# A change to a kernel

A Trainium2 kernel in raw Bass. Each change is traced through the code before it is run; then its result is given, and at the end why.

## The inputs

From the reference program:

~~~python
kernel_name = 'mk_gnn_resnorm_d4_gnn_r8_887f20'
~~~

The reference program's inputs, by name, type and shape:

~~~text
x: float32 [1250, 1024]
src: int32 [21250]
dst: int32 [21250]
L0_gnn_qmask: float32 [50, 60, 2]
L0_gnn_W1: float32 [1024, 512]
L0_gnn_b1: float32 [512]
L0_gnn_gate_w: float32 [4, 1024, 1]
L0_gnn_gate_b: float32 [4, 1]
L1_gnn_W_self0: float32 [1024, 1024]
L1_gnn_W_neigh0: float32 [1024, 1024]
L1_gnn_b0: float32 [1024]
L1_gnn_W_self1: float32 [1024, 1024]
L1_gnn_W_neigh1: float32 [1024, 1024]
L1_gnn_b1: float32 [1024]
L2_gnn_W: float32 [1024, 1024]
L2_gnn_a: float32 [1, 2048]
L3_gnn_W: float32 [1024, 1024]
L3_gnn_b: float32 [1024]
~~~

## The kernel

This version passes the check below. Parts that the changes do not touch are left out, as marked.

~~~python
import numpy as np
import concourse.bass as bass
from concourse import mybir
from contextlib import ExitStack
from dataclasses import dataclass
from itertools import accumulate
N, D, E = 1250, 1024, 21250
T = 125
NT = N // T
NC = E // T
HW = 512
PER = E // N
MARGIN = 250
RING = 8
BATCH = 10
# ... lines 16 to 21 left out
WIN = [(max(0, (T * c - MARGIN) // PER), min(N - 1, (T * c + T - 1 + MARGIN) // PER)) for c in range(NC)]
SPAN = [[b for b in range(NB) if BLOCK[b][0] <= hi and lo < BLOCK[b][1]] for lo, hi in WIN]
C_FIRST = [min(c for c in range(NC) if b in SPAN[c]) for b in range(NB)]
C_LAST = [max(c for c in range(NC) if b in SPAN[c]) for b in range(NB)]
# ... lines 26 to 28 left out
X_AT = [X_FROM + u * (NC - X_FROM) // X_UNITS for u in range(X_UNITS)]
X_END = [X_AT[8 * n + 7] for n in range(8)]
# ... lines 31 to 41 left out
    def wait_ge(self, sem, v):
        if v > self.seen.get(id(sem), 0):
            self.eng.wait_ge(sem, v)
            self.seen[id(sem)] = v
# ... lines 46 to 68 left out
def numbered(*kinds):
    at = [j for j, job in enumerate(JOBS) if job.kind in kinds]
    return at, {j: i for i, j in enumerate(at)}
# ... lines 72 to 77 left out
for _j, _job in enumerate(JOBS):
    if _job.w >= 0:
        LAST_X[_job.w] = _j
FIRST_X = {h: next(j for j, job in enumerate(JOBS) if job.w == h) for h in LAST_X}
# ... lines 82 to 94 left out
FI = {j: i for i, j in enumerate(FJ)}
PJ = [j for j, job in enumerate(JOBS) if job.kind in ("gate", "att", "kept", "loop") or job.second]
PI = {j: i for i, j in enumerate(PJ)}
J0 = {k: next(j for j, job in enumerate(JOBS) if job.kind == "gate" and job.layer == k) for k in range(4)}
# ... lines 99 to 126 left out
for _j, _job in enumerate(JOBS):
# ... lines 128 to 133 left out
ATT = [_j for _j, _job in enumerate(JOBS) if _job.kind == "att"]
# ... lines 135 to 165 left out
def banks():
    idle, had, held, bank, before = list(range(6)), [None] * 6, {}, {}, {}
    for j, job in enumerate(JOBS):
        if job.kind == "x1":
            b = 4 + j % 2
            bank[j], before[j], had[b] = b, had[b], j
            continue
        b = idle.pop(0)
        bank[j], before[j] = b, had[b]
        had[b] = j
        if job.kind in ("mean", "self"):
# ... lines 177 to 179 left out
            else:
                idle += [bank[other], b] if JOBS[other].kind == "mean" else [b, bank[other]]
                had[bank[other]] = had[b] = j
        else:
            idle.append(b)
    return bank, before
BANK, BEFORE = banks()
PARTNER = {}
for _j, _job in enumerate(JOBS):
    if _job.second:
        PARTNER[_j] = next(i for i, o in enumerate(JOBS) if o.kind in ("mean", "self") and o.kind != _job.kind
                           and (o.d, o.half, o.layer) == (_job.d, _job.half, _job.layer))
W2_AT = {}
for _j, _job in enumerate(JOBS):
    if _job.layer == 1 and _job.half == 0 and (_job.kind == "self" or (_job.kind == "z" and _job.d > 3)):
        W2_AT[_j] = len(W2_AT)
def r_uses():
    of, by, n = {}, {}, 0
    for j, job in enumerate(JOBS):
# ... lines 199 to 210 left out
def tail_groups():
    of, all_ = {}, [6 + i % 2 for i in range(3 * NT + 1)]
    amid = {}
    for j, job in enumerate(JOBS):
# ... lines 215 to 245 left out
STORE = {j: i for i, j in enumerate(STORES)}
def gnn_program(nc, xT, x, es, ed, win, W1, b1, gw, gb, Ws0, Wn0, b0, Ws1, Wn1, bb1, W2, a2, W3, b3, out):
    f32, fr, bf, f16 = mybir.dt.float32, mybir.dt.float32r, mybir.dt.bfloat16, mybir.dt.float16
    i16, i32 = mybir.dt.int16, mybir.dt.int32
# ... lines 250 to 254 left out
    a_d = dram("a_d", (NT, 128, NT * T), i16)
    at_d = dram("at_d", (NT, 128, NT * T), i16)
# ... lines 257 to 270 left out
    with ctx:
        def sb(name, shape, dt, c=None):
            return (c or ctx).enter_context(nc.sbuf_tensor(name, shape, dt))
        def sem(name):
            return ctx.enter_context(nc.semaphore(name))
        te, ve, ac, po, sy = nc.tensor, nc.vector, nc.scalar, nc.gpsimd, nc.sync
# ... lines 277 to 289 left out
        DIS, D3 = DR[:, 0, :], DR[:, 1, :]
        DEGI = sb("DEGI", [T, NT], f32)
        sm = sb("sm", [128, 16], f32)
        flags = sb("flags", [1, 2], i32)
        WC = sb("WC", [128, 2, 8], f32)
        WP = sb("WP", [128, 2, 2, 8], f32)
        GB = sb("GB", [128, 4], f32)
        PQ = [[sb(f"P{i}", [T, NT], f32), sb(f"Q{i}", [T, NT], f32)] for i in range(2)]
        RS = sb("RS", [T, NT], f32)
        st = sb("st", [T, NT, 12], f32)
        mv = sb("mv", [T, NT, 6], f32)
        bank = [ctx.enter_context(nc.psum_tensor(f"bank{i}", [128, HW], f32)) for i in range(8)]
        Zh = sb("Zh", [T, NT, HW], fr)
        Zl = sb("Zl", [T, NT, HW], fr)
        GF = sb("G", [128, NT, HW], f32)
        G = GF[0:T, :, :]
        GW = sb("GW", [128, 2, D], f32)
        B = sb("B", [128, HW], f32)
        GSF = sb("GSF", [128, D], bf)
        GS, GS2 = GSF[0:T, :], GSF[:, 0:HW]
        Mh = [sb("Mh0", [T, NT, T], fr)]
        Ml = [sb("Ml0", [T, NT, T], fr)]
        TF = [sb(f"Tt{i}", [128, NT * T], f32) for i in range(2)]
        Tt = [t[0:T, :].rearrange("p (a c) -> p a c", c=T) for t in TF]
        ArF = [sb(f"Ar{i}", [128, NT, T], i16) for i in range(2)]
        Ar = [t[0:T, :, :] for t in ArF]
        PB = sb("PB", [T, NT, T], f32)
# ... lines 317 to 329 stand in the diff
        AT16 = [sb(f"AT16{i}", [128, NT, T], i16, ca) for i in range(2)]
        A16 = [t[0:T, :, :] for t in AF16]
        ca.close()
        Mh += [sb(f"Mh{i}", [T, NT, T], fr) for i in (1, 2)]
        Ml += [sb(f"Ml{i}", [T, NT, T], fr) for i in (1, 2)]
        RF = [sb(f"R{i}", [128, HW], f32) for i in range(4)]
        UF = [sb(f"U{i}", [128, HW], f32) for i in range(2)]
        R, U = [r[0:T, :] for r in RF], [u[0:T, :] for u in UF]
        XB = sb("XO", [128, 2 * D], f32)
        XF = [XB[:, i * D:(i + 1) * D] for i in range(2)]
        XO = [t[0:T, :] for t in XF]
        T3 = [TF[0][:], TF[1][:], XB[:, 0:NT * T]]
        Tt.append(XB[0:T, 0:NT * T].rearrange("p (a c) -> p a c", c=T))
        XT = sb("XT", [128, 8, T], f32)
        ZA = [(Zh[:, n, :], Zl[:, n, :]) for n in range(NT)]
        ZB = [(wh[n][0:T, :], wl[n][0:T, :]) for n in range(NSLOT)] + [(t[0:T, 0:HW], t[0:T, HW:2 * HW]) for t in XL]
        STG = [ws[0][:], ws[1][:]] + [TF[i // 2][:, (i % 2) * HW:(i % 2) * HW + HW] for i in range(4)] + [u[:] for u in UF] + \
            [GW[:, 1, f * HW:(f + 1) * HW] for f in range(2)]
        d_edge, d_gb, d_b = sem("d_edge"), sem("d_gb"), sem("d_b")
        d_stage = [sem(f"d_stage{i}") for i in range(10)]
        d_xs = [sem(f"d_xs{i}") for i in range(2)]
        d_ar = [sem(f"d_ar{i}") for i in range(2)]
        d_t = [sem(f"d_t{i}") for i in range(2)]
        d_m = [sem(f"d_m{i}") for i in range(3)]
        d_r = [sem(f"d_r{i}") for i in range(4)]
        d_gw = [sem(f"d_gw{i}") for i in range(2)]
        d_yl = [sem(f"d_yl{i}") for i in range(2)]
# ... lines 357 to 363 left out
        s_pad, s_p, s_zz = sem("s_pad"), sem("s_p"), sem("s_zz")
        s_pool0, s_flag, s_a16, s_ok, s_ol, s_ch, s_ev = (sem(n) for n in (
            "s_pool0", "s_flag", "s_a16", "s_ok", "s_ol", "s_ch", "s_ev"))
# ... lines 367 to 408 left out
        def build_over(q):
            q.wait_ge(s_ch, NC)
# ... lines 411 to 437 left out
        def slab_split(q, g):
            if on_pool(g):
                q.wait_ge(s_wlp, pool_slabs(g))
            else:
                q.wait_ge(s_wlv, g + 1 - pool_slabs(g))
        def stage_free(q, g):
# ... lines 444 to 449 left out
            if o is not None:
                slab_split(q, o)
# ... lines 452 to 457 left out
        def h_of(f, d):
            return next(j for j, job in enumerate(JOBS) if job.layer == 1 and job.second and (job.half, job.d) == (f, d))
        def u_free(q, j):
            prev = [o for o in PJ if o < j and (JOBS[o].kind in ("att", "kept", "loop") or JOBS[o].second)]
            if len(prev) < 2:
                for g in range(8, 16):
                    if staging(g) > 5:
                        slab_split(q, g)
# ... lines 466 to 469 left out
        def sync_program(_):
            q = Waiter(sy)
            def stage(g):
                h, k = divmod(g, 8)
                stage_free(q, g)
                sy.dma_start(STG[staging(g)], WHALF[h][k * 128:(k + 1) * 128, :]).then_inc(d_stage[staging(g)], 16)
            def load_bias(src, last):
                if last is not None:
                    q.wait_ge(s_post, PI[last] + 1)
                sy.dma_start(B[:], src.rearrange("(o c) -> o c", o=1).partition_broadcast(128)
                             .rearrange("p o c -> p (o c)")).then_inc(d_b, 16)
            def load_gate(k):
                if k == 1:
                    for g in range(6, 8):
                        slab_split(q, g)
# ... lines 485 to 488 left out
                sy.dma_start(GW[:, k % 2, :], gw[k].rearrange("c o -> o c").partition_broadcast(128)
                             .rearrange("p o c -> p (o c)")).then_inc(d_gw[k % 2], 16)
            def load_r(i, src):
                r_release(q, i - 4)
                sy.dma_start(RF[i % 4][:], src).then_inc(d_r[i % 4], 16)
            def load(j):
                job = JOBS[j]
                if job.kind in ("x1", "z", "self"):
# ... lines 497 to 507 left out
                    sy.dma_start(xs[i % 2][:], src.rearrange("p (k n) -> p k n", k=8)).then_inc(d_xs[i % 2], 16)
# ... lines 509 to 518 left out
                if job.kind == "kept":
                    t_release(q, T_BEFORE[j])
                    m_stored(q, ATT[job.d])
                    sy.dma_start(TF[t_slot(j)][:], m_d[job.d]).then_inc(d_t[t_slot(j)], 16)
# ... lines 523 to 538 left out
                sy.dma_start(ArF[i % 2][:], src).then_inc(d_ar[i % 2], 16)
            def store_left(d):
                q.wait_ge(s_pu, d + 1)
                q.wait_ge(d_ul[d % 2], 16 * (d // 2))
                sy.dma_start(ul_d[d], UF[d % 2][:]).then_inc(d_ul[d % 2], 16)
            def late(j):
                job = JOBS[j]
                if j == LAST_GATE + 2:
                    q.wait_ge(s_post, PI[J0[3]])
                    for i in range(2):
                        sy.dma_start(GW[:, i, :], a2[0:1, i * D:(i + 1) * D].partition_broadcast(128)
                                     .rearrange("p o c -> p (o c)")).then_inc(d_gw[i], 16)
                if j in W2_AT:
# ... lines 552 to 554 left out
                    sy.dma_start(RF[i % 4][:], W2[k * 128:(k + 1) * 128, h * HW:(h + 1) * HW]).then_inc(d_r[i % 4], 16)
                    return
                if j + 2 < NJ and JOBS[j + 2].kind == "att":
                    o = j + 2
                    q.wait_ge(s_mul, e_done(o))
                    sy.dma_start(m_d[JOBS[o].d], T3[t_slot(o)]).then_inc(d_m[JOBS[o].d % 3], 16)
# ... lines 561 to 568 left out
                    if d == 0:
                        store_left(NT - 1)
                    load_r(R_OF[j][0], x[d * T:d * T + 128, HW:D])
                elif job.kind == "gate" and job.layer == 3:
                    q.wait_ge(d_ul[d % 2], 16 * (d // 2 + 1))
                    load_r(R_OF[j][0], ul_d[d])
                elif R_OF[j]:
                    L = {2: 0, 3: 1, 4: 2}[job.layer]
                    x_stored(q, fin_of(L, d))
                    load_r(R_OF[j][0], x_d[L][d][:, f * HW:(f + 1) * HW])
            def result(j):
                if finishes(j) != 3:
                    return
                d, r = JOBS[j].d, R[R_OF[j][0] % 4]
                q.wait_ge(s_xr, d + 1)
                o = out[d * T:(d + 1) * T, HW:D]
                sy.dma_start(o[0:120, :], r[0:120, :]).then_inc(d_or[0], 16)
                sy.dma_start(o[120:T, :], r[120:T, :]).then_inc(d_or[1], 16)
            def store_x1(d):
                q.wait_ge(s_g, d + 1)
                q.wait_ge(d_yl[d % 2], 16 * (d // 2))
                sy.dma_start(yl_d[d], GF[:, d, :]).then_inc(d_yl[d % 2], 16)
            def store_counts(b):
                q.wait_ge(s_a16, b + 1)
                q.wait_ge(d_a[b % 2], 16 * (b // 2))
                sy.dma_start(a_d[b].rearrange("p (a c) -> p a c", c=T), AF16[b % 2][:]).then_inc(d_a[b % 2], 16)
                q.wait_ge(s_te, at_group(b, 2) + 1)
# ... lines 596 to 602 stand in the diff
            load(1)
            sy.dma_start(GB[:], gb.rearrange("k o -> o k").partition_broadcast(128).rearrange("p o k -> p (o k)")) \
                .then_inc(d_gb, 16)
            load_bias(b1, None)
            load_gate(0)
            load_gate(1)
            for b in range(NT):
                if b + 2 < NT:
                    load(b + 2)
                store_counts(b)
                if b == NT - 3:
                    load(J0[0])
                    load(J0[0] + 1)
            for d in range(NT - 1):
                store_x1(d)
            for j in range(NT - 1, NJ + 3):
                if j == J0[3]:
                    build_over(q)
                if j < NJ:
                    late(j)
                if j == J0[0]:
                    store_x1(NT - 1)
                for i in LOAD_AT.get(j, []):
                    if i >= 2:
                        load(i)
                for g in STAGE_AT.get(j, []):
                    stage(g)
# ... lines 630 to 634 left out
        def tensor_program(_):
            q = Waiter(te)
            big = {}
            def x_part(j, k, upper=True):
                job, i = JOBS[j], XI[j]
                o = bank[BANK[j]][0:T, :]
# ... lines 641 to 647 left out
                slab_split(q, g)
                if upper:
                    te.matmul(o, xh[i % 2][:, k, :], wh[s][:], start=(k == 0), stop=False)
                te.matmul(o, xh[i % 2][:, k, :], wl[s][:], start=False, stop=False)
                m = te.matmul(o, xl[i % 2][:, k, :], wh[s][:], start=False, stop=(k == 7))
                if k == 7:
                    m.then_inc(s_mm, 1)
            def x0_upper(k):
                q.wait_ge(s_xh, 1)
                q.wait_ge(s_wh, k + 1)
                te.matmul(bank[BANK[0]][0:T, :], xh[0][:, k, :], wh[k][:], start=(k == 0), stop=False)
# ... lines 659 to 663 left out
            def attention_row(j):
# ... lines 665 to 671 left out
                te.matmul(bank[b][0:T, 0:T], PQ[0][1][:, d:d + 1].to_broadcast([T, T]), ident[0:T, 0:T],
                          start=True, stop=True).then_inc(s_tt, 1)
            def at_part(b, n):
# ... lines 675 to 678 left out
                    q.wait_ge(s_te, i - 1)
                for k in range(u, w):
                    m = te.transpose(bank[6 + i % 2][0:T, (k - u) * T:(k - u + 1) * T], Af[b % 2][:, k, :],
                                     ident[0:T, 0:T])
                m.then_inc(s_tt, 1)
            def rows(i, b, which):
                q.wait_ge(s_q, which.stop)
                for n, d in enumerate(which):
                    m = te.matmul(bank[b][0:T, n * T:(n + 1) * T], PQ[0][0][:, d:d + 1].to_broadcast([T, T]),
                                  ident[0:T, 0:T], start=True, stop=True)
                m.then_inc(s_tt, 1)
            def first_rows():
                q.wait_ge(s_p, 4)
                q.wait_ge(s_te, ROW_GROUP - 1)
                rows(ROW_GROUP, 6 + ROW_GROUP % 2, range(0, 4))
            def zeroed(b, stop):
                w = NT * (BLOCK[b][1] - BLOCK[b][0])
                if b >= 4 and not stop:
                    q.wait_ge(s_ev, b - 3)
                return te.matmul(bank[b % 4][0:T, 0:w], zz[0:T, 0:T], zz[0:T, 0:w], start=not stop, stop=stop)
            def chunk(c):
                lo_, hi_ = WIN[c]
                q.wait_ge(s_ol, c // BATCH + 1)
                q.wait_ge(s_ok, c + 1)
                for b in SPAN[c]:
                    if c == C_FIRST[b] and b >= 4:
# ... lines 705 to 715 stand in the diff
                q.wait_ge(s_flag, 2)
                v = te.value_load(flags[0:1, 0:1], min_val=0, max_val=T)
                before = dict(q.seen)
                with te.If(v < 1):
                    for c in range(NC):
                        chunk(c)
                        if c in X0_AT:
                            x0_upper(X0_AT.index(c))
                        for u in range(X_UNITS):
                            if X_AT[u] == c:
                                x_part(u // 8, u % 8, u >= 8)
                        for b in range(NT - 1):
                            for n in range(3):
                                if c == C_LAST[3 * b + 2] + 4 + 2 * n:
                                    at_part(b, n)
                        if c == C_LAST[3 * NT - 4] + 10:
                            first_rows()
                after, q.seen = q.seen, before
                with te.Else():
                    te.sem_inc(gP, 1)
                    for t in range(NT):
                        for b in range(3 * t, 3 * t + 3):
                            zeroed(b, False)
                            w = NT * (BLOCK[b][1] - BLOCK[b][0])
# ... lines 740 to 746 stand in the diff
                            for n in range(3):
                                at_part(t, n)
                        if t == NT - 2:
                            first_rows()
                        if t < 8:
                            x_product(t)
                q.seen = {k: min(n, after.get(k, 0)) for k, n in q.seen.items()}
                for k in range(4):
                    x_part(8, k)
                for n in range(3):
                    at_part(NT - 1, n)
                for k in range(4, 8):
                    x_part(8, k)
            def m_product(j):
                job, i = JOBS[j], MI[j] % 3
                o = bank[BANK[j]][0:T, :]
                z = NT * z_generation(job)
                bank_free(q, j)
                full = job.kind in ("gate", "att", "kept")
                order = LAST_ORDER if j == LAST_GATE else range(NT)
                for n, s in enumerate(order):
                    part = m_done(j) - (j in MSPLIT and s < blocks_of(j, EARLY).stop)
                    zh, zl = z_tile(z + s)
                    q.wait_ge(s_mh, part)
                    q.wait_ge(s_zh, z + s + 1)
                    q.wait_ge(s_zl, z + s + 1)
                    te.matmul(o, Mh[i][:, s, :], zh, start=(n == 0), stop=False)
                    if full:
                        te.matmul(o, Mh[i][:, s, :], zl, start=False, stop=False)
                        q.wait_ge(s_ml, part)
                        m = te.matmul(o, Ml[i][:, s, :], zh, start=False, stop=(n == NT - 1))
                    else:
                        if s == NT - 1:
                            q.wait_ge(s_ml, part)
                            with te.If(big["v"] > 0):
                                for r in range(NT):
                                    te.matmul(o, Ml[i][:, r, :], z_tile(z + r)[0], start=False, stop=False)
                        m = te.matmul(o, Mh[i][:, s, :], zl, start=False, stop=(s == NT - 1))
# ... lines 785 to 789 left out
            def row_sums(j):
# ... lines 791 to 795 left out
                for c in range(NT // 2):
                    m = te.matmul(bank[6 + d % 2][0:T, 0:1], GW[0:T, d % 2, c * T:(c + 1) * T], ones[0:T, 0:1],
                                  start=(c == 0), stop=(c == NT // 2 - 1))
                m.then_inc(s_row, 1)
            def tail(j):
# ... lines 801 to 803 left out
                for i, what, b in GROUPS[j]:
# ... lines 805 to 813 left out
                    if what == "row":
                        q.wait_ge(s_post, PI[j] + 1)
                        col = PQ[(job.layer + 1) % 2][0]
                        te.matmul(bank[b][0:T, 0:T], col[:, job.d:job.d + 1].to_broadcast([T, T]), ident[0:T, 0:T],
                                  start=True, stop=True).then_inc(s_tt, 1)
                        continue
                    if what == "wc":
                        q.wait_ge(s_wc, 1)
                        a, g = divmod(job.d, 2)
                        for k in range(4):
                            m = te.matmul(bank[b][:, k * 128:(k + 1) * 128],
                                          WC[:, a, 4 * g + k:4 * g + k + 1].to_broadcast([128, 128]), ident[:, :],
# ... lines 826 to 834 left out
                    for k in range(4):
                        m = te.transpose(bank[b][:, k * T:(k + 1) * T], src[:, (4 * n + k) * 128:(4 * n + k + 1) * 128],
# ... lines 837 to 840 left out
            for j in range(NT - 1, NJ + 3):
# ... lines 842 to 852 left out
                if j == J0[0]:
                    q.wait_ge(s_flag, 3)
                    q.wait_ge(s_g, NT)
                    te.matmul(bank[5][0:1, 0:1], sm[0:T, 3:4], ones[0:T, 0:1], start=True, stop=True).then_inc(s_row, 1)
                if j == J0[0] + 4:
                    q.wait_ge(s_flag, 4)
                    big["v"] = te.value_load(flags[0:1, 1:2], min_val=0, max_val=T)
        def scalar_program(_):
            q = Waiter(ac)
            def slab(g):
# ... lines 863 to 868 left out
                ac.copy(wh[g % NSLOT][:], STG[staging(g)]).then_inc(s_wh, 1)
            def first(j):
                job = JOBS[j]
                if job.kind in ("x1", "z", "self"):
                    i = XI[j]
                    q.wait_ge(d_xs[i % 2], 16 * (i // 2 + 1))
                    if i >= 2:
                        q.wait_ge(s_mm, XJ[i - 2] + 1)
                    ac.copy(xh[i % 2][:], xs[i % 2][:]).then_inc(s_xh, 1)
                    return
                i = MI[j]
                if i >= 3:
                    q.wait_ge(s_mm, MJ[i - 3] + 1)
                if job.kind in ("gate", "att"):
                    q.wait_ge(s_mul, e_done(j))
                    src = Tt[t_slot(j)]
                elif job.kind == "kept":
                    q.wait_ge(d_t[t_slot(j)], 16 * (job.d // 2 + 1))
                    src = Tt[t_slot(j)]
                else:
                    a = AI[j]
                    q.wait_ge(d_ar[a % 2], 16 * (a // 2 + 1))
                    if job.kind == "loop":
                        q.wait_ge(s_diag, NT * job.half + job.d + 1)
                    src = Ar[a % 2]
                ac.copy(Mh[i % 3][:], src[:]).then_inc(s_mh, 1)
            def first_part(j, part):
# ... lines 896 to 899 left out
                ac.copy(Mh[MI[j] % 3][:, blocks, :], Tt[t_slot(j)][:, blocks, :]).then_inc(s_mh, 1)
            def tanh(j, blocks):
# ... lines 902 to 905 left out
                q.wait_ge(s_pad, 6)
                for s in range(blocks.start, blocks.stop):
                    q.wait_ge(s_q, NT * k + s + 1)
                    m = ac.activation(t[:, s, :], PB[:, d, :], ACT.Tanh, bias=PQ[k % 2][1][:, s:s + 1])
# ... lines 910 to 914 left out
            def sums(j):
# ... lines 916 to 918 left out
                if d < 2:
                    for g in range(72, 80):
                        slab_split(q, g)
# ... lines 922 to 927 left out
                for s in range(NT):
                    m = ac.activation(t[:, s, :], PB[:, d, :], ACT.Identity, bias=PQ[0][0][:, s:s + 1])
                m.then_inc(s_sum, 1)
            def exps(j):
                q.wait_ge(s_leak, JOBS[j].d + 1)
                ac.activation(Tt[t_slot(j)], Tt[t_slot(j)], ACT.Exp, scale=-1.0).then_inc(s_exp, 1)
            def z_upper(i, n, src, scale):
                if scale is None:
                    ac.copy(z_tile(i)[0], src).then_inc(s_zh, 1)
                else:
                    ac.activation(z_tile(i)[0], src, ACT.Copy, scale=scale[:, n:n + 1]).then_inc(s_zh, 1)
            def post(j):
# ... lines 940 to 943 left out
                elif job.kind == "z":
                    q.wait_ge(s_mm, j + 1)
                    z_upper(z_index(job), d, bank[BANK[j]][0:T, :], D3 if job.layer == 4 else None)
# ... lines 947 to 950 left out
                elif job.layer == 1 and job.second:
                    q.wait_ge(s_post, PI[j] + 1)
                    ac.activation(U[d % 2], U[d % 2], ACT.Relu).then_inc(s_relu, 1)
                elif job.kind in ("att", "kept"):
# ... lines 955 to 957 left out
                    p = bank[BANK[j]][0:T, :]
                    ac.activation(U[0], p, ACT.Relu, scale=RS[:, d:d + 1]).then_inc(s_elu, 1)
                    ac.activation(U[1], p, ACT.Exp, scale=RS[:, d:d + 1]).then_inc(s_elu, 1)
            def apply(j):
# ... lines 962 to 971 left out
                q.wait_ge(s_pad, 8)
# ... lines 973 to 981 left out
                chain("a", ac.activation(X[:, 0:HW], left, ACT.Identity, bias=m[:, 5:6], scale=m[:, 3:4]))
                ac.activation(X[:, HW:D], right, ACT.Identity, bias=m[:, 5:6], scale=m[:, 3:4]).then_inc(s_xo, 1)
                q.wait_ge(s_own["a"], own["a"])
                q.wait_ge(s_xo, i + 1)
                ac.dma_start(x_d[f][JOBS[j].d], XF[i % 2][:]).then_inc(d_xo[i % 2], 16)
            def result(j):
# ... lines 988 to 991 left out
                ac.activation(G[:, d, :], G[:, d, :], ACT.Identity, bias=mv[:, d, 5:6], scale=mv[:, d, 3:4]) \
# ... lines 993 to 995 left out
                ac.dma_start(o[0:120, :], G[0:120, d, :]).then_inc(d_ol[0], 16)
                ac.dma_start(o[120:T, :], G[120:T, d, :]).then_inc(d_ol[1], 16)
            def tail(j):
# ... lines 999 to 1001 left out
                for i, what, b in GROUPS[j]:
                    q.wait_ge(s_tt, i + 1)
                    if what == "wc":
                        a, g = divmod(job.d, 2)
                        q.wait_ge(s_w2, 16)
                        ac.copy(GW[:, a, g * HW:(g + 1) * HW], bank[b][:]).then_inc(s_te, 1)
# ... lines 1008 to 1011 left out
                    if what == "row":
                        ac.activation(PB[:, job.d, :], bank[b][0:T, 0:T], ACT.Identity,
# ... lines 1014 to 1017 left out
                    ac.copy(XT[:, 4 * n:4 * n + 4, :], bank[b][:, 0:4 * T].rearrange("p (a c) -> p a c", c=T)) \
                        .then_inc(s_te, 1)
                    n += 1
                if n:
# ... lines 1022 to 1027 left out
                    ac.dma_start(dst, XT[:, 0:4 * n, :]).then_inc(d_xt, 16)
            def attention_row(j):
# ... lines 1030 to 1033 left out
                ac.copy(PB[:, JOBS[AMID_AT[j]].d, :], bank[b][0:T, 0:T]).then_inc(s_te, 1)
            def z_first(d):
                q.wait_ge(s_g, d + 1)
                q.wait_ge(s_deg, 2 if d < 5 else 4)
                z_upper(d, d, G[:, d, :], DIS)
            def rows(b, which):
                n = len(which)
                q.wait_ge(d_gb, 16)
                ac.activation(PB[:, which.start:which.stop, :], bank[b][0:T, 0:n * T].rearrange("p (a c) -> p a c", c=T),
                              ACT.Identity, bias=GB[0:T, 0:1]).then_inc(s_te, 1)
            def counts(t):
                for n, (u, w) in enumerate(CUTS):
                    b = 3 * t + n
                    q.wait_ge(s_ch, C_LAST[b] + 1)
                    if t >= 2 and n == 0:
                        q.wait_ge(s_tt, at_group(t - 2, 2) + 1)
                        q.wait_ge(s_a16, t - 1)
                    ac.activation(Af[t % 2][:, :, u:w], bank[b % 4][0:T, 0:NT * (w - u)].rearrange("p (i s) -> p s i", s=NT),
                                  ACT.Copy).then_inc(s_ev, 1)
                if t >= 2:
                    q.wait_ge(d_a[t % 2], 16 * (t // 2))
                q.wait_ge(s_ev, 3 * t + 3)
                q.wait_ge(s_pad, 2)
                ac.copy(A16[t % 2], Af[t % 2][:]).then_inc(s_a16, 1)
            def counts_turned(t):
                for n, (u, w) in enumerate(COLS3):
                    i = at_group(t, n)
                    q.wait_ge(s_tt, i + 1)
                    if t >= 2 and n == 0:
                        q.wait_ge(d_at[t % 2], 16 * (t // 2))
# ... lines 1064 to 1070 stand in the diff
            first(0)
            for g in range(8):
# ... lines 1073 to 1082 stand in the diff
                if t == 8:
                    for d in range(3, 5):
                        z_first(d)
                    q.wait_ge(s_tt, ROW_GROUP + 1)
                    rows(6 + ROW_GROUP % 2, range(0, 4))
            tanh(J0[0], blocks_of(J0[0], EARLY))
            first_part(J0[0], EARLY)
            for d in range(5, NT - 1):
                z_first(d)
            tanh(J0[0] + 1, blocks_of(J0[0] + 1, EARLY))
            build_over(q)
            for j in range(NT - 1, NJ + 3):
                attention_row(j)
                if j in TAIL_FIRST:
                    tail(j - 3)
                for i in FIRST_AT.get(j, []):
                    if i in MSPLIT:
                        first_part(i, EARLY)
                    elif i not in ESPLIT:
                        first(i)
                if j in EXP_AT:
                    exps(EXP_AT[j])
                if j == LAST_GATE:
                    for g in range(8, 16):
                        slab(g)
                if j - 2 < NJ:
                    apply(j - 2)
# ... lines 1110 to 1113 left out
                if j + 1 in MSPLIT:
# ... lines 1115 to 1117 left out
                    first(j + 2)
# ... lines 1119 to 1126 left out
        def vector_program(_):
# ... lines 1128 to 1185 left out
            def row_scale(j):
                d = JOBS[j].d
                q.wait_ge(s_row, 2 + d + 1)
                chain("v", ve.tensor_scalar(RS[:, d:d + 1], bank[6 + d % 2][0:T, 0:1], 1e-5, None, ALU.add))
# ... lines 1190 to 1251 left out
            def post(j):
                job = JOBS[j]
                d = job.d
                p = bank[BANK[j]][0:T, :]
# ... lines 1256 to 1279 left out
                elif job.kind in ("mean", "self"):
# ... lines 1281 to 1286 left out
                    pa, ps = bank[BANK[pa]][0:T, :], bank[BANK[ps]][0:T, :]
# ... lines 1288 to 1358 left out
            def x1_post(d):
# ... lines 1360 to 1365 left out
                ve.tensor_tensor(G[:, d, :], bank[BANK[d]][0:T, :], B[0:T, :], ALU.add).then_inc(s_g, 1)
# ... lines 1367 to 1373 left out
            def large_known():
                q.wait_ge(s_row, 2)
                ve.tensor_copy(flags[0:1, 1:2], bank[5][0:1, 0:1]).then_inc(s_flag, 1)
                q.wait_ge(s_flag, 4)
                big["v"] = ve.value_load(flags[0:1, 1:2], min_val=0, max_val=T)
            def prologue():
                ve.memset(zz[:], 0.0).then_inc(s_zz, 1)
                q.wait_ge(d_edge, 48)
                chain("v", ve.tensor_copy(ef[:], ei[:]))
                mine()
                chain("v", ve.tensor_tensor(wt[:, 0, :], wn_[:, 0, :], ef[:, 1, :], ALU.subtract))
                chain("v", ve.tensor_tensor(wt[:, 1, :], ef[:, 1, :], wn_[:, 1, :], ALU.subtract))
                mine()
                chain("v", ve.reduce_max(sm[0:T, 0:1], wt[:].rearrange("p a c -> p (a c)"), AXX))
                mine()
                ve.tensor_scalar(sm[0:T, 1:2], sm[0:T, 0:1], 0.0, None, ALU.is_gt).then_inc(s_flag, 1)
                chain("v", ve.tensor_scalar(hi[:], ef[:, 0, :], 1.0 / T, -62.0 / T, ALU.mult, ALU.add))
                mine()
                chain("v", ve.tensor_scalar(lo[:], hi[:], 12582912.0, None, ALU.add))
                mine()
                chain("v", ve.tensor_scalar(hi[:], lo[:], -12582912.0, None, ALU.add))
                mine()
                q.wait_ge(s_row, 1)
                ve.tensor_copy(flags[0:1, 0:1], bank[7][0:1, 0:1]).then_inc(s_flag, 1)
                chain("v", ve.scalar_tensor_tensor(lo[:], hi[:], -float(T), ef[:, 0, :], ALU.mult, ALU.add))
                chain("v", ve.scalar_tensor_tensor(key[:], ef[:, 1, :], float(NT), hi[:], ALU.mult, ALU.add))
                mine()
# ... lines 1401 to 1415 stand in the diff
                n = NT * (WIN[c][1] + 1 - WIN[c][0])
                ve.tensor_scalar(oK[c % RING][:, 0:n], iot[:, 0:n], kb[:, c:c + 1], None, ALU.is_equal).then_inc(s_ok, 1)
            def build():
                q.wait_ge(s_flag, 2)
                v = ve.value_load(flags[0:1, 0:1], min_val=0, max_val=T)
                before, mark = dict(q.seen), dict(own)
                with ve.If(v < 1):
                    for c in range(HEAD, NC):
                        if c % BATCH == 0:
                            low_part(c // BATCH)
                        key_part(c)
                        for g in range(8):
                            if c == X_AT[g] - 6:
                                slab(g)
                        for n in range(NT - 1):
# ... lines 1431 to 1437 stand in the diff
                        if c in (150, 155, 160):
                            d = (150, 155, 160).index(c)
                            z_lower(d, d, G[:, d, :], DIS)
                after, q.seen = q.seen, before
                own.update(mark)
                with ve.Else():
                    q.wait_ge(s_ol, 1)
                    q.wait_ge(s_ok, HEAD)
                    for g in range(8):
                        slab(g)
                    second(0)
                    for t in range(NT):
                        for b in range(3 * t, 3 * t + 3):
                            w = NT * (BLOCK[b][1] - BLOCK[b][0])
# ... lines 1452 to 1458 stand in the diff
                        if t < 8:
                            second(t + 1)
                        if t < 7:
                            x1_post(t)
                        if t == 5:
                            degrees(0, 5)
                        if t == 8:
                            for d in range(3):
                                z_lower(d, d, G[:, d, :], DIS)
                q.seen = {k: min(n, after.get(k, 0)) for k, n in q.seen.items()}
                x1_post(7)
                second(NT - 1)
                for d in range(3, 5):
                    z_lower(d, d, G[:, d, :], DIS)
                degrees(5, NT)
                times(J0[0], EARLY)
                x1_post(8)
                second_part(J0[0], EARLY)
                large()
                for d in range(5, NT - 1):
                    z_lower(d, d, G[:, d, :], DIS)
                times(J0[0] + 1, EARLY)
            def degrees(u, w):
                q.wait_ge(s_te, at_group(w - 1, 2) + 1)
                chain("v", ve.reduce_sum(DEG[:, u:w], DEG3[:, u:w, :], AXX))
                mine()
                chain("v", ve.tensor_scalar(DD[:, 0, u:w], DEG[:, u:w], 1.0, None, ALU.max))
# ... lines 1486 to 1536 left out
        def gpsimd_program(_):
            q = Waiter(po)
            def mine():
                q.wait_ge(s_own["p"], own["p"])
            def rsqrt(o, v, tmp, exponent):
                chain("p", po.tensor_tensor(o, v, exponent, ALU.pow))
                mine()
                chain("p", po.tensor_tensor(tmp, o, o, ALU.mult))
                mine()
                chain("p", po.tensor_tensor(tmp, tmp, v, ALU.mult))
                mine()
                chain("p", po.tensor_scalar(tmp, tmp, -0.5, 1.5, ALU.mult, ALU.add))
                mine()
                return po.tensor_tensor(o, o, tmp, ALU.mult)
            def slab(g):
                q.wait_ge(s_wh, g + 1)
                po.tensor_tensor(wl[g % NSLOT][:], STG[staging(g)], wh[g % NSLOT][:].bitcast(f32), ALU.subtract) \
                    .then_inc(s_wlp, 1)
            def ahead(j):
# ... lines 1556 to 1561 left out
                if job.layer == 1:
# ... lines 1563 to 1565 left out
                    po.tensor_tensor(UF[d % 2][:], RF[r[0] % 4][:], RF[r[1] % 4][:], ALU.add).then_inc(s_pu, 1)
                else:
                    q.wait_ge(s_zl, 3 * NT + d + 1)
                    q.wait_ge(s_post, PI[j] + 1)
                    po.tensor_tensor(G[:, d, :], R[r[0] % 4], G[:, d, :], ALU.add).then_inc(s_pu, 1)
            def second(j):
                job = JOBS[j]
                if job.kind != "att":
                    return
                d, t = job.d, Tt[t_slot(j)]
                s = GW[0:T, d % 2, 0:5 * T].rearrange("p (a c) -> p a c", c=T)
                q.wait_ge(s_mul, e_done(j))
                if d >= 2:
                    q.wait_ge(s_row, 2 + d - 1)
                po.tensor_tensor(s, t[:, 0:5, :], t[:, 5:10, :], ALU.add).then_inc(s_half, 1)
            def soon(j):
                if finishes(j) is None:
                    return
                i = FI[j]
                m = mv[:, JOBS[j].d, :]
                if i >= NT:
                    q.wait_ge(s_xo, i - NT + 1)
                q.wait_ge(s_post, PI[j] + 1)
                chain("p", rsqrt(m[:, 3:4], m[:, 2:3], m[:, 4:5], half[0:T, 0:1]))
                mine()
                po.tensor_scalar(m[:, 5:6], m[:, 0:1], m[:, 3:4], -1.0, ALU.mult, ALU.mult).then_inc(s_rstd, 1)
            def rsqrt_degrees(u, w, n):
                q.wait_ge(s_deg, n)
                rsqrt(DR[:, :, u:w], DD[:, :, u:w], DT[:, :, u:w], half[0:T, :].rearrange("p (a c) -> p a c", a=2)[:, :, u:w]) \
# ... lines 1595 to 1600 stand in the diff
                             pattern=[[-1, 128]], channel_multiplier=1).then_inc(s_pool0, 1)
            po.memset(ones[:], 1.0).then_inc(s_pool0, 1)
            chain("p", po.memset(half[:], -0.5))
            mine()
# ... lines 1605 to 1615 stand in the diff
                for i in FIRST_AT.get(j, []):
                    second(i)
                if j == J0[0]:
                    build_over(q)
                    q.wait_ge(s_deg, 4)
                    for i, t in enumerate(XF):
                        po.memset(t[96:128, :], 0.0).then_inc(s_pad, 1)
                        q.wait_ge(s_pad, 7 + i)
                if j == LAST_GATE:
                    for g in range(8, 16):
                        if on_pool(g):
                            slab(g)
                for g in SLAB_AT.get(j, []):
                    if on_pool(g):
                        slab(g)
                if j < NJ:
                    ahead(j)
                    soon(j)
        block = ctx.enter_context(nc.Block())
        block.tensor(tensor_program)
        block.vector(vector_program)
        block.scalar(scalar_program)
        block.gpsimd(gpsimd_program)
        block.sync(sync_program)
_OUTS = [((N, D), "float32")]
def kernel(**inputs):
    import numpy as _np
    import concourse.bacc as _bacc
    from concourse import mybir as _mybir
    from concourse.bass_utils import run_bass_kernel_spmd as _run
# ... lines 1646 to 1652 stand in the diff
        "x": _np.pad(x, ((0, 3), (0, 0))),
        "es": get["src"].reshape(NC, T).T,
        "ed": get["dst"].reshape(NC, T).T,
        "win": win,
        "W1": get["L0_gnn_W1"], "b1": get["L0_gnn_b1"], "gw": get["L0_gnn_gate_w"], "gb": get["L0_gnn_gate_b"],
        "Ws0": get["L1_gnn_W_self0"], "Wn0": get["L1_gnn_W_neigh0"], "b0": get["L1_gnn_b0"],
        "Ws1": get["L1_gnn_W_self1"], "Wn1": get["L1_gnn_W_neigh1"], "bb1": get["L1_gnn_b1"],
        "W2": get["L2_gnn_W"], "a2": get["L2_gnn_a"], "W3": get["L3_gnn_W"], "b3": get["L3_gnn_b"],
    }
    args, named = [], {}
    for name, a in arrays.items():
        a = _np.ascontiguousarray(a)
        named[f"in_{name}"] = a
        args.append(nc.dram_tensor(f"in_{name}", a.shape, _mybir.dt.from_np(a.dtype), kind="ExternalInput").ap())
    o = nc.dram_tensor("out_0", _OUTS[0][0], _mybir.dt.float32, kind="ExternalOutput").ap()
    gnn_program(nc, *args, o)
    r = _run(nc, [named], core_ids=[0])
    return r.results[0]["out_0"]
~~~

## The check

Each version is built for the chip and then run in the instruction-level simulator with its race detector on. The run must end, and the outputs must be finite and agree with the reference within bounds. A version can fail by a data race, a semaphore race, a deadlock, NaN or inf, wrong values, a read of memory that it has not written, or a refusal by the build. The simulator fills memory that was never written with NaN and refuses most reads of bytes that still belong to an earlier tile.

## Change 1, to the kernel above

~~~diff
--- before.py
+++ after.py
@@ -317,13 +317,14 @@
         ca = ExitStack()
         ei = sb("ei", [T, 2, NC], i32, ca)
         ef = sb("ef", [T, 2, NC], f32, ca)
-        wn_ = sb("wn_", [T, 3, NC], f32, ca)
+        wn_ = sb("wn_", [T, 3, NC], i16, ca)
         wt = sb("wt", [T, 2, NC], f32, ca)
         hi, lo, key, kb = (sb(n, [T, NC], f32, ca) for n in ("hi", "lo", "key", "kb"))
         lo16 = sb("lo16", [T, NC], f16, ca)
         iot = sb("iot", [T, KEYS], f16, ca)
         oK = [sb(f"oK{i}", [T, KEYS], bf, ca) for i in range(RING)]
-        oL = [sb(f"oL{i}", [T, BATCH, T], bf, ca) for i in range(2)]
+        oL = [sb(f"oL{i}", [T, T, BATCH], bf, ca) for i in range(2)]
+        place = sb("place", [T, T, BATCH], f16, ca)
         zz = sb("zz", [128, HW], bf, ca)
         Af = [sb(f"Af{i}", [T, NT, T], f32, ca) for i in range(2)]
         AF16 = [sb(f"A16{i}", [128, NT, T], i16, ca) for i in range(2)]
@@ -596,7 +597,7 @@
                 q.wait_ge(d_at[b % 2], 16 * (b // 2))
                 sy.dma_start(at_d[b].rearrange("p (a c) -> p a c", c=T), AT16[b % 2][:]).then_inc(d_at[b % 2], 16)
             sy.dma_start(ei[:, 0, :], es).then_inc(d_edge, 16)
-            sy.dma_start(ei[:, 1, :], ed).then_inc(d_edge, 16)
+            sy.dma_start(wn_[:], win.rearrange("p (a c) -> p a c", a=3)).then_inc(d_edge, 16)
             load(0)
             for g in range(8):
                 stage(g)
@@ -705,11 +706,11 @@
                         q.wait_ge(s_ev, b - 3)
                     u, w = max(lo_, BLOCK[b][0]), min(hi_ + 1, BLOCK[b][1])
                     m = te.matmul(bank[b % 4][0:T, NT * (u - BLOCK[b][0]):NT * (w - BLOCK[b][0])],
-                                  oL[c // BATCH % 2][:, c % BATCH, :], oK[c % RING][:, NT * (u - lo_):NT * (w - lo_)],
+                                  oL[c // BATCH % 2][:, :, c % BATCH], oK[c % RING][:, NT * (u - lo_):NT * (w - lo_)],
                                   start=(c == C_FIRST[b]), stop=(c == C_LAST[b]), skip_group_check=True)
                 m.then_inc(s_ch, 1)
             def build():
-                q.wait_ge(s_pool0, 3)
+                q.wait_ge(s_pool0, 4)
                 q.wait_ge(s_zz, 1)
                 q.wait_ge(s_flag, 1)
                 te.matmul(bank[7][0:1, 0:1], sm[0:T, 1:2], ones[0:T, 0:1], start=True, stop=True).then_inc(s_row, 1)
@@ -740,7 +741,7 @@
                             with te.Fori(0, NC) as c:
                                 te.wait_ge(gS, 2)
                                 te.sem_clear(gS)
-                                te.matmul(bank[b % 4][0:T, 0:w], oL[0][:, 0, :], oK[0][:, 0:w], start=False,
+                                te.matmul(bank[b % 4][0:T, 0:w], oL[0][:, :, 0], oK[0][:, 0:w], start=False,
                                           stop=False).then_inc(gP, 1)
                             zeroed(b, True).then_inc(s_ch, C_LAST[b] - (C_LAST[b - 1] if b else -1))
                         if t < NT - 1:
@@ -1064,7 +1065,7 @@
                     q.wait_ge(s_pad, 4)
                     ac.activation(AT16[t % 2][0:T, u:w, :], bank[6 + i % 2][0:T, 0:(w - u) * T]
                                   .rearrange("p (a c) -> p a c", c=T), ACT.Copy, accum_out=DEG3[:, t, n:n + 1]).then_inc(s_te, 1)
-            ac.dma_start(wn_[:], win.rearrange("p (a c) -> p a c", a=3)).then_inc(d_edge, 16)
+            ac.dma_start(ei[:, 1, :], ed).then_inc(d_edge, 16)
             q.wait_ge(s_zz, 1)
             for n in range(NT):
                 ac.copy(GF[96:128, n, :], zz[96:128, :]).then_inc(s_zz, 1)
@@ -1073,10 +1074,17 @@
                 slab(g)
             first(1)
             for t in range(NT):
-                if t >= 2:
+                if t > 4:
                     first(t)
                 counts(t)
+                if 1 <= t < 4:
+                    first(t + 1)
                 counts_turned(t)
+                if t == 1:
+                    q.wait_ge(s_pad, 4)
+                    slab_split(q, 5)
+                    for i in range(2):
+                        ac.copy(TF[i][96:128, :], zz[96:128, 0:1].to_broadcast([32, NT * T])).then_inc(s_pad, 1)
                 if t == 7:
                     for d in range(3):
                         z_first(d)
@@ -1401,15 +1409,15 @@
                 chain("v", ve.tensor_copy(lo16[:], lo[:]))
                 chain("v", ve.tensor_tensor(kb[:], key[:], wn_[:, 2, :], ALU.subtract))
                 mine()
-                q.wait_ge(s_pool0, 1)
+                q.wait_ge(s_pool0, 2)
                 low_part(0)
                 for c in range(HEAD):
                     key_part(c)
             def low_part(i):
                 if i >= 2:
                     q.wait_ge(s_ch, BATCH * (i - 1))
-                ve.tensor_tensor(oL[i % 2][:], lo16[:, BATCH * i:BATCH * (i + 1)].unsqueeze(2).to_broadcast([T, BATCH, T]),
-                                 iot[:, 0:T].unsqueeze(1).to_broadcast([T, BATCH, T]), ALU.is_equal).then_inc(s_ol, 1)
+                ve.tensor_tensor(oL[i % 2][:], lo16[:, BATCH * i:BATCH * (i + 1)].unsqueeze(1).to_broadcast([T, T, BATCH]),
+                                 place[:], ALU.is_equal).then_inc(s_ol, 1)
             def key_part(c):
                 if c >= RING:
                     q.wait_ge(s_ch, c - RING + 1)
@@ -1431,7 +1439,7 @@
                             if c == X_AT[8 * n] - 8 if n < 8 else c == NC - 8:
                                 second(n)
                         for n in range(7):
-                            if c == X_END[n] + 4:
+                            if c == X_END[n] + RING:
                                 x1_post(n)
                         if c == C_LAST[14] + 12:
                             degrees(0, 5)
@@ -1452,7 +1460,7 @@
                             with ve.Fori(0, NC) as c:
                                 ve.wait_ge(gP, 1)
                                 ve.sem_clear(gP)
-                                ve.tensor_scalar(oL[0][:, 0, :], iot[:, 0:T], lo[:, bass.ds(c, 1)], None,
+                                ve.tensor_scalar(oL[0][:, :, 0], iot[:, 0:T], lo[:, bass.ds(c, 1)], None,
                                                  ALU.is_equal).then_inc(gS, 1)
                                 ve.tensor_scalar(oK[0][:, 0:w], iot[:, 0:w], float(NT * BLOCK[b][0]), key[:, bass.ds(c, 1)],
                                                  ALU.add, ALU.is_equal).then_inc(gS, 1)
@@ -1595,6 +1603,8 @@
                     .then_inc(s_deg, 1)
             po.iota(iot[:], [[1, KEYS]], base=0, channel_multiplier=0, allow_small_or_imprecise_dtypes=True) \
                 .then_inc(s_pool0, 1)
+            po.iota(place[:], [[1, T], [0, BATCH]], base=0, channel_multiplier=0, allow_small_or_imprecise_dtypes=True) \
+                .then_inc(s_pool0, 1)
             chain("p", po.memset(ident[:], 0.0))
             mine()
             po.affine_select(out=ident[:], in_=ident[:], compare_op=ALU.not_equal, fill=1.0, base=0,
@@ -1605,11 +1615,6 @@
             for i, t in enumerate(AF16 + AT16):
                 po.memset(t[96:128, :, :], 0.0).then_inc(s_pad, 1)
                 q.wait_ge(s_pad, i + 1)
-            for i, t in enumerate(TF):
-                for g in range(2 + 2 * i, 4 + 2 * i):
-                    slab_split(q, g)
-                po.memset(t[96:128, :], 0.0).then_inc(s_pad, 1)
-                q.wait_ge(s_pad, 5 + i)
             rsqrt_degrees(0, 5, 1)
             rsqrt_degrees(5, NT, 3)
             for j in range(NT - 1, NJ + 3):
@@ -1646,7 +1651,7 @@
     nc = _bacc.Bacc("TRN2", target_bir_lowering=False, num_devices=1)
     get = {k: _np.asarray(v) for k, v in inputs.items()}
     x = get["x"]
-    win = _np.array([[lo for lo, hi in WIN], [hi for lo, hi in WIN], [NT * lo for lo, hi in WIN]], _np.float32)
+    win = _np.array([[lo for lo, hi in WIN], [hi for lo, hi in WIN], [NT * lo for lo, hi in WIN]], _np.int16)
     win = _np.tile(win.reshape(1, 3 * NC), (T, 1))
     arrays = {
         "xT": x.reshape(NT, T, 8, 128).transpose(0, 3, 2, 1).reshape(NT, 128, 8 * T),
~~~

### Trace

1. Diff in order.
   - `wn_` goes f32 to i16. `oL` goes [T,BATCH,T] to [T,T,BATCH]. New `place` f16 [T,T,BATCH].
   - The `win` load moves to sync, and the `ed` load moves to scalar (`d_edge`).
   - `chunk` and the fallback matmul index `oL[..][:, :, k]`. The tensor wait on `s_pool0` goes 3 to 4.
   - Scalar: `first(2..4)` move to after `counts(1..3)`. Zeroing of `TF[i][96:128]` arrives at t == 1.
   - Vector: wait on `s_pool0` goes 1 to 2, `low_part` compares with `place`, `x1_post` goes from +4 to +RING, the fallback writes `oL[0][:, :, 0]`.
   - Pool: an iota into `place`; the TF memsets and their `slab_split` waits are removed.
   - Host: `win` is int16.

2. Range and dtype of `win`. The largest value is NT*lo, at most 10*1249 = 12490, below 32767. DRAM and SBUF are both int16, so the DMA does not cast. Readers are Vector subtractions with fp32 partners; the Trainium skill (VectorE page) says compute is fp32 and integers are converted, exact below 2^24. The slice `wn_[:, 1, :]` starts 340 bytes in, a multiple of 2. Values are unchanged.

3. `d_edge`: sync adds 16 for `es` and 16 for `win`, scalar adds 16 for `ed`. The vector waits 48, the full sum of all three, so no partial completion meets it.

4. Space. Per partition the `ca` group grows 2500 - 1020 = 1480 bytes. Its sum: ei 1360, ef 1360, wn_ 1020, wt 1360, four [T,NC] 2720, lo16 340, oL 5000, place 2500, zz 1024, Af 10000, A16 5000, AT16 5000 = 36684, plus 9 buffers of KEYS*2. The window is at most 38 nodes (380 keys) and a fallback block about 42 nodes (420), so KEYS near 420 gives 7560, total 44244. What replaces it after `ca.close()`: four [T,NT,T] 20000, R 8192, U 4096, XO 8192, XT 4000 = 44480. On these raw sums the later group still sets the peak. KEYS is in a left-out line; with 512 the sum would be 45900, 1420 above it, against an unseen total. Nothing printed shows an overflow.

5. `place` contents. Pattern `[[1, T], [0, BATCH]]` gives place[p, t, k] = t, 0..124, exact in f16. lo16[:, 10i:10i+10] broadcast on the middle axis gives oL[p, t, k] = (lo[p, 10i+k] == t). Chunk c reads `oL[c // BATCH % 2][:, :, c % BATCH]`: c = 0 takes k 0 of slot 0, c = 57 takes k 7 of slot 1, c = 169 takes k 9 of slot 0. These are the former one-hots at element step 10, a free-dimension step within the tile. The fallback writes and reads the same `[:, :, 0]`.

6. Who writes `place` before its first read? Pool's increments on `s_pool0` are iot 1, place 2, ident 3, ones 4. The vector waits 2 before `low_part(0)`. Tensor's 4 needs all four, including `ones`. The ident fill is behind `mine()`. Address reuse: the final `low_part(16)` feeds chunks 160..169, and `build_over` waits `s_ch` NC, so that read is finished.

7. Slot reuse in `oL`: `low_part(i)` waits `s_ch` 10(i-1), the end of batch i-2. The layout change leaves this intact.

8. Scalar order. x-loads issued: 0, 1 before the loop; t = 1, 2, 3 give 2, 3, 4; t = 5..9 give 5..9. None is missed or repeated, so `s_xh` counts hold.

9. Can an earlier `first(t+1)` deadlock? It waits `s_mm` t, whose last unit is at chunk X_AT[8t-1], while tensor may stall at `at_part(t, 2)`, which waits `s_te` i-1 and so needs group (t, 0), evacuated only by `counts_turned(t)`. C_LAST for blocks 5, 8, 11 is 35, 52, 69, so those stalls stand at chunks 43, 60, 77. Required: X_AT[7] <= 43, X_AT[15] <= 60, X_AT[23] <= 77 (x units come before `at_part` in a chunk). With X_UNITS 64 and X_FROM 24 these are 39, 58, 76; with X_FROM 26 they are 41, 59, 77. At 27 the third is 78 and would hang. X_FROM is in a left-out line. The move stops at t < 4; one more would need X_AT[31] <= 94. The printed lines show no violated inequality, but this margin is narrow.

10. The fallback branch: `x_product(t-1)` is issued before the blocks of tile t, so `s_mm` t is already coming when `first(t+1)` waits. Vector's `second(2)` at t = 1 needs `s_xh` 3, which scalar gives after `counts(1)`, whose blocks are finished. No cycle.

11. `x1_post(n)` at X_END[n]+8. Is it always reached below 170? X_END[6] = X_AT[55], about 149 for X_FROM 24; +8 = 157. At that c, `key_part(c)` waits `s_ch` c-7 = X_END[n]+1, and the x unit follows that chunk. Bank reuse: `x_part(n+2, 0)` at X_AT[8n+16] waits for this post; tensor by then has passed chunk X_END[n], nine units (about 20 chunks) earlier, so vector can arrive. The `degrees(0, 5)` call at C_LAST[14]+12 = 98 needs tensor at chunk 94. Any x unit by then needs a post whose X_END is at most about 74, issued by 82. z_lower at 150 needs tensor at 145: posts needed lie by about 133. Closed.

12. TF zeroing on scalar. Slabs 2..5 stage through TF. `slab_split(q, 5)` waits `s_wlv` 6 as vector does slabs 0..7 in order, and scalar's own copies precede that through `s_wh`. The old four waits are therefore covered by one. The source `zz[96:128, 0:1]` broadcasts to [32, 1250]; `s_zz` was already waited by scalar, and start partition 96 matches on both sides. `tanh` writes TF partitions up to 124 and waits `s_pad` 6, meaning both copies have completed.

13. `s_pad` totals: pool 1..4, scalar 5..6, pool 7..8. Scalar waits 4 before adding, so the early wait on 2 or 4 is met only by pool. Pool's XF memsets follow `build_over` and `s_deg` 4, which depends on `counts_turned(9)`, later in scalar's strict FIFO. Increments from two engines do not mix.

14. `zz` is now also read by scalar at t == 1. Its bytes are reused only after `s_ch` NC, and the last blocks' matmuls need `s_ev` 26, from `counts(8)`, after that copy in the same queue. In the other branch `zeroed` carries the same `s_ev` wait. Ordered.

15. Weighing: no fault is certain. The riskiest new accesses are the `place` read, closed by `q.wait_ge(s_pool0, 2)`, and the TF clear, closed by `slab_split(q, 5)` and `s_pad` 6. The remaining doubt is the hang inequality of step 9 with X_FROM unseen, then space. The forecast is a pass.

Verdict before the run: it passes the check (chance of passing: 80 in 100).

### Result

The version passed the check. It also gave the right result on a Trainium2 chip.

## Why change 1 passed

A near version deadlocked:

~~~text
DeadlockException: Deadlock detected!
simulate(): machine quiescent with 26 timeline(s) still parked — deadlock:
  core 0 I-10513: parked on SemWait { wait: SyncWait { sync_type: semaphore, id: 151, ant_name: Some("s_ch"), wait_mode: sem_ge_imm, wait_value: Some(130), wait_reg: None }, receive_overhead_ns: 7 }
  core 0 I-14053: parked on SemWait { wait: SyncWait { sync_type: semaphore, id: 169, ant_name: Some("s_mm"), wait_mode: sem_ge_imm, wait_value: Some(6), wait_reg: None }, receive_overhead_ns: 8 }
[cut]
~~~

From that version to this one:

~~~diff
--- before.py
+++ after.py
@@ -1075,6 +1075,8 @@
             first(1)
             for t in range(NT):
+                if t > 4:
+                    first(t)
                 counts(t)
-                if 2 <= t + 1 < NT:
+                if 1 <= t < 4:
                     first(t + 1)
                 counts_turned(t)
~~~

The place most easily broken is the point where scalar issues `first(t + 1)`. `at_part(b, n)` holds tensor with `q.wait_ge(s_te, i - 1)`. For n = 2 that is the evacuation of group (b, 0), which scalar does in `counts_turned(b)`.

The near version puts `first(t + 1)` between `counts(t)` and `counts_turned(t)` for every later t. At t = 6, `first(7)` waits `s_mm` 6, the end of x unit 47. Block 20 ends at chunk 120, so `at_part(6, 2)` stands after chunk 128. There `s_ch` is 129, and `key_part(137)` waits for 130.

The message prints exactly `s_ch` 130 and `s_mm` 6. The match to vector and scalar is likely, since it names no engine and the tensor line is cut. Scalar waits for tensor, tensor for scalar, and vector is held behind them. This implies `X_AT[47]` above 128.

`if 1 <= t < 4:` with `if t > 4:` prevents this: `first(7)` now follows `counts_turned(6)`. The early loads kept are 2, 3 and 4. They need units 7, 15 and 23 by chunks 43, 60 and 77, and the pass agrees. The deciding rule is a cyclic wait, from the code and the message. The chip result was also right.

The trace in hindsight. The forecast was right. Step 9 decided it: it found the cycle the near version met, though it tested only the early loads 2 to 4 and the next one. 

Step 9 rested on left-out `X_FROM` and `X_UNITS`. Its samples 24 and 26 were guesses. The near run got past `first(6)`, so likely `X_AT[39]` is at most 111. With 64 units, 24 gives 112, and only 16 to 21 fit both that and `X_AT[47]` above 128. Step 11 used the same sample; with 16 to 21 its 149 becomes 148 or 149.

Step 4 guessed KEYS, and step 12 assumed from left-out helpers that slabs 0 to 5 are all vector's. The result settles the hang and space doubts.

To carry over. When a load that waits for tensor progress moves ahead of a PSUM evacuation on one engine's in-order queue, compare, for each trip, the chunk that releases the load with the chunk where tensor stalls for that evacuation.
